# A change to a kernel

A Trainium2 kernel in raw Bass. Each change is traced through the code before it is run; then its result is given, and at the end why.

## The inputs

The reference program's inputs, by name, type and shape:

~~~text
x: float32 [8, 128, 256]
ctx_2048: float32 [8, 128, 256]
L0_attn_Wq: float32 [1024, 256]
L0_attn_Wk: float32 [2048, 256]
L0_attn_Wv: float32 [2048, 256]
L0_attn_Wb: float32 [16, 256]
L0_attn_Wa: float32 [8, 256]
L0_attn_Wg: float32 [1024, 256]
L0_attn_Wo: float32 [256, 1024]
L0_attn_A_log: float32 [8]
L0_attn_dt_bias: float32 [8]
L0_attn_conv_q: float32 [1024, 4]
L0_attn_conv_k: float32 [2048, 4]
L0_attn_conv_v: float32 [2048, 4]
L0_attn_o_norm_w: float32 [128]
L0_xattn_time_decay: float32 [256]
L0_xattn_time_first: float32 [256]
L0_ffn_gate_w: float32 [12, 256]
L0_ffn_w1: float32 [12, 32, 256]
L0_ffn_w2: float32 [12, 256, 32]
L0_ffn_w3: float32 [12, 32, 256]
~~~

## The kernel

This version passes the check below. Parts that the changes do not touch are left out, as marked.

~~~python
from contextlib import ExitStack
import numpy as np
import concourse.bass as bass
from concourse import mybir
ALU = mybir.AluOpType
ACT = mybir.ActivationFunctionType
AX = mybir.AxisListType.X
F32 = mybir.dt.float32
BF16 = mybir.dt.bfloat16
P = 128
B, L, C = 8, 128, 256
H, D, NH, TAPS = 8, 128, 2, 4
# ... lines 13 to 18 stand in the diff
CAP = -(-(B * L * 5) // (E_ * 4))
BIG = 1e30
KQ = 3 * P
UNITS = [(t, half) for half in range(2) for t in (1, 2, 0)] + [(t, half) for t in (3, 4) for half in range(2)]
NU = len(UNITS)
RING = 4
FEW = 3
class Signal:
    def __init__(self, sem, names, step=1, credit=0):
        self.sem, self.names, self.step, self.credit = sem, names, step, credit
        self.per = len(names) * step
        self.seen = 0
    def at(self, name, rnd=0):
        return (rnd + self.credit) * self.per + (self.names.index(name) + 1) * self.step
    def next(self, name):
        assert self.names[self.seen % len(self.names)] == name, (name, self.names[self.seen % len(self.names)])
        self.seen += 1
# ... lines 36 to 53 stand in the diff
FIRST_TENSOR_ORDER = ("0 1 2 3 4 5 dt0 dt1 dt2 6 ca cs 7 nrm 8 9 " + E_STEPS + " vt0 vt1 vt2 vt3").split()
class Ring:
    def __init__(self, banks, tiles, filled, emptied):
        self.banks, self.names, self.by, self.filled_sem = banks, [n for n, _ in tiles], dict(tiles), filled
        self.fills = Signal(filled, self.names)
        self.empties = {e: Signal(emptied[e], [n for n in self.names if self.by[n] == e], credit=1) for e in "VS"}
    def tile(self, name):
        return self.banks[self.names.index(name) % FEW]
    def emptied(self, name):
        return self.empties[self.by[name]]
# ... lines 64 to 68 left out
def rep(ap, axis, n):
    shape = list(ap.shape)
    assert shape[axis] == 1
    shape[axis] = n
    return ap.broadcast_to(shape)
def build(nc, x, ctxt, w_qkv, w_gate, conv_w, w_ba, w_o, a_log, dt_bias, o_norm, t_decay, t_first,
          gate_w, w13, w2, consts, masks, y_init, expand, out):
    with ExitStack() as ctx:
        scope = [ctx]
        def sb(name, shape, dt=F32):
            return scope[0].enter_context(nc.sbuf_tensor(name, shape, dt))
        def sem(name):
            return ctx.enter_context(nc.semaphore(name))
# ... lines 82 to 113 left out
        sq = sb("sq", [P, B, KQ])
        DT1 = sb("DT1", [P, B, KQ])
        vT = sb("vT", [P, B, 2 * L])
        Vn2 = [sb(f"Vn{i}", [P, CH, D]) for i in range(2)]
        xn = Vn2[0][:, :, :].rearrange("p c d -> p (c d)").rearrange("p (b c) -> p b c", b=B)
        baT = sq[:, :, :].rearrange("p b n -> p (b n)")[0:24, 0:B * L]
# ... lines 120 to 128 stand in the diff
        nr = sb("nr", [P, 24])
        rb = sb("rb", [P, CH])
        ri = sb("ri", [P, CH])
        rqs = [sb(f"rq{i}", [P, B]) for i in range(2)]
# ... lines 133 to 141 stand in the diff
        Xd = sb("Xd", [P, CH, 64])
        T32 = Xc
        T64 = sb("T64", [P, CH, 64])
        W1 = sb("W1", [P, B, D])
        R2 = sb("R2", [P, B, D])
# ... lines 147 to 171 left out
        xn2 = sb("xn2", [P, B, C])
        lg = [sb(f"lg{i}", [P, B, E_]) for i in range(8)]
        r8 = [sb(f"r8_{i}", [P, B]) for i in range(4)]
        tot = sb("tot", [P, 2 * B + 1, E_])
# ... lines 176 to 183 stand in the diff
        s_x = [Signal(sem(f"x_loaded_{i}"), ["x"], 16) for i in range(2)]
        s_first = Signal(sem("first_inputs_loaded"), ["constants", "w_ba"], 16)
        s_ld = Signal(sem("loaded"), ["inputs"], 16)
        N_LD = 9
        s_w = Signal(sem("projection_weights_loaded"), ["w"], 16)
        s_cw = Signal(sem("convolution_weights_loaded"), ["cw"], 16)
        s_wg = Signal(sem("gate_weights_loaded"), ["wg"], 16)
        s_pro = Signal(sem("projected"), [f"u{u}" for u in range(NU)])
        s_tap = Signal(sem("first_tap_done"), [f"u{u}" for u in range(NU)])
        s_cv = Signal(sem("convolution_step_done"), [f"u{u}_{s}" for u in range(NU) for s in (1, 2, 3)], credit=1)
        s_si = Signal(sem("silu_done"), [f"u{u}" for u in range(NU)], credit=1)
        prep = Ring(bank[0:3], PREP, sem("prep_tile_filled"), {"V": sem("vector_emptied_prep_tile"), "S": sem("scalar_emptied_prep_tile")})
        post = Ring(bank[3:6], SOLVE, sem("solve_tile_filled"), {"V": sem("vector_emptied_solve_tile"), "S": sem("scalar_emptied_solve_tile")})
        s_wo = Signal(sem("output_weights_loaded"), ["wo"], 16)
# ... lines 198 to 209 stand in the diff
        s_ms = Signal(sem("mean_square_ready"), ["0", "1"])
        s_rt = Signal(sem("root_ready"), ["rt"])
        s_c2 = Signal(sem("norm_chain"), ["ri", "rb", "rr", "rq"])
        s_c4 = Signal(sem("mean_square_chain"), ["s0", "m0", "s1", "m1", "r", "f"])
        s_ch = sem("vector_chain")
        PRE_D = (["var"] + ["xn" + str(b) for b in range(B)] + [f"xt{i}" for i in range(4)] + ["bparity", "gz", "gl"])
        s_preD = Signal(sem("vector_prologue"), PRE_D)
        s_preA = Signal(sem("scalar_prologue"), ["sdev", "ba0", "ba1", "sig", "gexp", "aexp"])
        s_preP = Signal(sem("tensor_prologue"), [f"xt{i}" for i in range(4)] + ["ba0", "ba1", "ba"])
        s_preG = Signal(sem("pool_prologue"), ["zero"])
# ... lines 220 to 224 left out
        s_pp = Signal(sem("tensor_epilogue"), POST_P)
# ... lines 226 to 228 left out
        s_pa = Signal(sem("scalar_epilogue"), POST_A)
# ... lines 230 to 237 left out
        s_out = Signal(sem("stored"), [f"{i}" for i in range(4)], 16)
        block = ctx.enter_context(nc.Block())
        @block.sync
        def _(sp):
            for i in range(2):
                sp.dma_start(xres[:, 4 * i:4 * i + 4, :], x[4 * i:4 * i + 4].rearrange("b l c -> l b c")).then_inc(s_x[i].next("x"), 16)
            first = [(cst[:, :, :], consts.rearrange("k p n -> p k n")[:, 0:6, :]), (wba[:, :, :], w_ba)]
            for (dst, src), name in zip(first, s_first.names):
                sp.dma_start(dst, src).then_inc(s_first.next(name), 16)
            loads = [(seg[:, :, :], consts.rearrange("k p n -> p k n")[:, 6:8, :]), (cm[:, :], masks),
# ... lines 248 to 250 left out
            def load_projection(h):
                src = w_qkv[bass.ds(h, 1)] if not isinstance(h, int) else w_qkv[h:h + 1]
                sp.dma_start(wq[:, :, :, :], src.rearrange("o p k t n -> (o p) k t n")).then_inc(s_w.next("w"), 16)
            def load_convolution(h):
                src = conv_w[bass.ds(h, 1)] if not isinstance(h, int) else conv_w[h:h + 1]
                sp.dma_start(cw[:, :, :], src.rearrange("o p t n -> (o p) t n")).then_inc(s_cw.next("cw"), 16)
            def load_gate(h):
                src = w_gate[bass.ds(h, 1)] if not isinstance(h, int) else w_gate[h:h + 1]
                sp.dma_start(wg[:, :, :], src.rearrange("o p k n -> (o p) k n")).then_inc(s_wg.next("wg"), 16)
            def load_out(h):
# ... lines 261 to 304 stand in the diff
            for dst, src in loads:
                sp.dma_start(dst, src).then_inc(s_ld.sem, 16)
            start_solve()
            sp.wait_ge(s_cv.sem, s_cv.at(f"u{NU - 1}_3", 0))
            load_projection(1)
            load_convolution(1)
            phase(0, 0, True)
            phase(1, 1, True)
            with sp.Fori(0, (H - 4) // 2) as i:
                phase(2 * i + 2, 0, True)
# ... lines 315 to 322 stand in the diff
            sp.dma_start(sW2[:, :, :], w2).then_inc(s_ctx.next("w2"), 16)
            for i in range(4):
                sp.wait_ge(s_pd.sem, s_pd.at(f"f{i}"))
                sp.dma_start(out[2 * i:2 * i + 2].rearrange("b l c -> l b c"), xres[:, 2 * i:2 * i + 2, :]).then_inc(s_out.next(str(i)), 16)
            sp.wait_ge(s_out.sem, s_out.at("3"))
        @block.gpsimd
        def _(pool):
# ... lines 330 to 335 stand in the diff
            g.memset(sel[:, 32:63], 0.0)
            g.memset(sel[:, 31:32], 1.0).then_inc(s_preG.next("zero"), 1)
            pool.wait_ge(s_ld.sem, 16 * N_LD)
            pool.wait_ge(s_preD.sem, s_preD.at("gl"))
            def decay_rows(h):
                hs = bass.ds(h, 1) if not isinstance(h, int) else slice(h, h + 1)
                g.tensor_tensor(Gb[:, :, :], rep(lower.rearrange("p (o l) -> p o l", o=1), 1, B), rep(gl[:, :, hs], 2, L), ALU.mult).then_inc(s_gb.next("gb"), 1)
            decay_rows(0)
# ... lines 344 to 349 stand in the diff
            g.memset(Bb[:, :, :, 0:1], 0.0).then_inc(s_pg.next("col0"), 1)
            for cc in range(KC):
                pool.wait_ge(s_pd.sem, s_pd.at(f"pmax{cc}"))
                g.tensor_tensor(d2[:, cc], kT2[:, cc], Pp[:, cc, :, 1:L + 1], ALU.subtract).then_inc(s_pg.next(f"d2{cc}"), 1)
# ... lines 354 to 360 left out
            g.tensor_tensor(d1[:, 0], d1[:, 0], d5[:, 0], ALU.add).then_inc(s_pg.next("num0"), 1)
# ... lines 362 to 366 left out
        def _(act):
# ... lines 368 to 393 left out
            def silu(u, h):
# ... lines 395 to 397 left out
                src = acc[:, u % RING, :, :]
                if t == 0:
                    dst = kq[:, bs, P:2 * P]
                elif t < 3:
                    dst = kq[:, bs, :].rearrange("p b (s l n) -> p b s l n", s=3, n=NH)[:, :, 0:3:2, :, t - 1]
                    src = src.rearrange("p b (s l) -> p b s l", s=2)
                else:
                    dst = vT[:, bs, :].rearrange("p b (l n) -> p b l n", n=NH)[:, :, :, t - 3]
# ... lines 406 to 410 left out
            def decay(name, h):
                act.wait_ge(prep.fills.sem, prep.fills.at(name, h))
                if name == "cs":
                    a(colsum[:, :], prep.tile("cs")[:, 0:P], ACT.Copy).then_inc(prep.emptied("cs").next("cs"), 1)
                    return
                if name == "dt2":
                    ps = prep.tile("dt2")[:, :].rearrange("p (b l) -> p b l", b=B)
                    a(DT2[:, :, 0:64], ps, ACT.Exp)
                    a(DT2[:, :, 64:192].rearrange("p b (l n) -> p b l n", n=NH),
                      rep(ps.rearrange("p b (l o) -> p b l o", o=1), 3, NH), ACT.Exp).then_inc(prep.emptied("dt2").next("dt2"), 1)
# ... lines 421 to 423 left out
                ps = prep.tile(name)[:, :].rearrange("p (b l) -> p b l", b=4)
# ... lines 425 to 427 left out
                a(DT1[:, bs, P:2 * P], ps, ACT.Exp).then_inc(prep.emptied(name).next(name), 1)
            def take(name, h, dst, func, rows=slice(0, P), split=4):
                act.wait_ge(post.fills.sem, post.fills.at(name, h))
                return a(dst, post.tile(name)[rows, :].rearrange("p (b d) -> p b d", b=split), func)
            def solve_step(name, h):
                k = int(name[-1]) if name[-1].isdigit() else 0
# ... lines 434 to 439 stand in the diff
                    take(name, h, T32[96:128, :, :], ACT.Copy, slice(96, 128), CH).then_inc(post.emptied(name).next(name), 1)
                elif name == "yd":
                    act.wait_ge(s_xc.sem, s_xc.at("xc", h))
                    for q in range(4):
                        r = slice(BLK * q, BLK * q + BLK)
                        ins = a(Yd[r, :, BLK * q:BLK * q + BLK], Yc[r, :, :], ACT.Copy)
                        if q < 2:
                            a(Xd[r, :, BLK * q:BLK * q + BLK], Xc[r, :, :], ACT.Copy)
                    ins.then_inc(s_yd.next("yd"), 1)
                elif name[:2] == "mt":
                    take(name, h, T64[64:128, 8 * k:8 * k + 8, :], ACT.Copy, slice(64, 128), 8).then_inc(post.emptied(name).next(name), 1)
                elif name[:2] in ("w1", "w2"):
                    W = W1 if name[:2] == "w1" else W2
                    take(name, h, W[:, bs, :], ACT.Copy).then_inc(post.emptied(name).next(name), 1)
                elif name[:2] == "sq":
                    take(f"o{k}", h, sqO[:, bs, :], ACT.Square).then_inc(s_so2.next(str(k)), 1)
                elif name == "rt":
                    act.wait_ge(s_ms.sem, s_ms.at("1", h))
                    a(f2[:, :], f1[:, :], ACT.Sqrt).then_inc(s_rt.next("rt"), 1)
# ... lines 459 to 472 stand in the diff
                            silu(int(step[1:]), h + 1)
                    elif step[:2] in ("dt", "cs"):
                        if new:
                            decay(step, h + 1)
                    elif step == "nr":
                        if new:
                            act.wait_ge(prep.emptied("nrm").sem, prep.emptied("nrm").at("nrm", h + 1))
                            a(nr[:, :], ss[:, :], ACT.Sqrt).then_inc(s_nr.next("nr"), 1)
# ... lines 481 to 494 stand in the diff
                act.wait_ge(s_pp.sem, s_pp.at(f"k{i}"))
                a(kT2[:, i // 2, 4:8, :], bank[i][:, :].rearrange("p (b l) -> p b l", b=4), ACT.Copy).then_inc(s_pa.next(f"k{i}"), 1)
            for i in range(4):
                cc, half = i // 2, i % 2
                act.wait_ge(s_pp.sem, s_pp.at(f"v{i}"))
                a(vT2[:, cc, 4 * half:4 * half + 4, :], bank[4 + i][:, :].rearrange("p (b l) -> p b l", b=4), ACT.Copy).then_inc(s_pa.next(f"v{i}"), 1)
            for cc in range(KC):
                for name, src, d in (("e1b", d1, "d1"), ("e2b", d2, None), ("e1", d3, "q1"), ("e2", d4, "q2")):
# ... lines 503 to 506 left out
                    a(src[:, cc], src[:, cc], ACT.Exp).then_inc(s_pa.next(f"{name}{cc}"), 1)
# ... lines 508 to 532 left out
        def _(dve):
            v = nc.vector
            tt, ts, stt = v.tensor_tensor, v.tensor_scalar, v.scalar_tensor_tensor
# ... lines 536 to 561 left out
            def gates():
# ... lines 563 to 570 left out
                zz, ez, ra, r2, po = sm
# ... lines 572 to 588 left out
            def conv(u, s, h):
# ... lines 590 to 594 left out
                ps = bank[6 + u % 2][:, :].rearrange("p (b l) -> p b l", b=4)
                w = acc[:, u % RING, :, s:L]
                stt(w, ps[:, :, 0:L - s], cw[:, t, 3 - s:4 - s], w, ALU.mult, ALU.add).then_inc(s_cv.next(f"u{u}_{s}"), 1)
            def prepare(name, h, par):
                rq, rq2, Vn, AM1, AM2 = rqs[par], rq2s[par], Vn2[par], AM1s[par], AM2s[par]
                if name == "rb":
                    dve.wait_ge(prep.fills.sem, prep.fills.at("nrm", h))
                    by_token = prep.tile("nrm")[:, 0:P].rearrange("p (g j) -> p j g", g=4)[:, 0:6, :]
                    ts(ss[:, :].rearrange("p (j g) -> p j g", g=4), by_token, 1e-24, None, ALU.max).then_inc(prep.emptied("nrm").next("nrm"), 1)
                    dve.wait_ge(prep.emptied("nrm").sem, prep.emptied("nrm").at("nrm", h))
# ... lines 605 to 608 left out
                    dve.wait_ge(s_c2.sem, s_c2.at("rb", h))
                elif name == "rq":
                    dve.wait_ge(s_nr.sem, s_nr.at("nr", h))
                    v.reciprocal(rq[:, :], nr[:, CH:24]).then_inc(s_c2.next("rr"), 1)
                    dve.wait_ge(s_c2.sem, s_c2.at("rr", h))
                    ts(rq[:, :], rq[:, :], float(D) ** -0.5, None, ALU.mult).then_inc(s_c2.next("rq"), 1)
                    dve.wait_ge(s_c2.sem, s_c2.at("rq", h))
                    stt(rq2[:, :], rq[:, :], 1.0 / D, rq[:, :], ALU.mult, ALU.mult)
                elif name[:2] == "e1":
                    b = int(name[3])
                    if b % 4 == 0:
                        n = f"dt{b // 4}"
                        dve.wait_ge(prep.emptied(n).sem, prep.emptied(n).at(n, h))
                    dve.wait_ge(prep.fills.sem, prep.fills.at(name, h))
                    stt(AM1[:, b, :], prep.tile(name)[:, 0:KQ], rb[:, b:b + 1], DT1[:, b, :], ALU.mult, ALU.mult).then_inc(prep.emptied(name).next(name), 1)
                elif name[:2] == "e2":
                    i = int(name[3])
                    if i == 0:
                        dve.wait_ge(prep.emptied("dt2").sem, prep.emptied("dt2").at("dt2", h))
                    dve.wait_ge(prep.fills.sem, prep.fills.at(name, h))
                    for k, b in enumerate((2 * i, 2 * i + 1)):
                        ins = stt(AM2[:, b, :], prep.tile(name)[:, 192 * k:192 * k + 192], rb[:, B + b:B + b + 1], DT2[:, b, :], ALU.mult, ALU.mult)
                    ins.then_inc(prep.emptied(name).next(name), 1)
                else:
                    i = int(name[2])
                    dve.wait_ge(prep.fills.sem, prep.fills.at(name, h))
# ... lines 635 to 662 stand in the diff
                    ts(Yd[64:96, :, 96:128], ps[64:96], -1.0, None, ALU.mult).then_inc(done, 1)
                elif name[:2] == "my":
                    ts(Yd[0:64, 8 * k:8 * k + 8, 64:128], post.tile(name)[0:64, :].rearrange("p (c n) -> p c n", c=8), -1.0, None, ALU.mult).then_inc(done, 1)
                elif name[:2] == "r2":
                    tt(R2[:, bs, :], Vn[:, B + 4 * k:B + 4 * k + 4, :], post.tile(name)[:, :].rearrange("p (b d) -> p b d", b=4), ALU.subtract).then_inc(done, 1)
                elif name[:2] == "wo":
                    for j in range(2):
                        xx = xres[:, 2 * k + j, :]
                        ins = stt(xx, post.tile(name)[:, C * j:C * j + C], f4[:, 2 * k + j:2 * k + j + 1], xx, ALU.mult, ALU.add)
                    ins.then_inc(done, 1)
                elif name[:2] == "ms":
                    dve.wait_ge(s_so2.sem, s_so2.at(str(k), h))
                    v.reduce_sum(f3[:, bs], sqO[:, bs, :], axis=AX).then_inc(s_c4.next(f"s{k}"), 1)
                    dve.wait_ge(s_c4.sem, s_c4.at(f"s{k}", h))
                    tt(f3[:, bs], f3[:, bs], rq2[:, bs], ALU.mult).then_inc(s_c4.next(f"m{k}"), 1)
                    dve.wait_ge(s_c4.sem, s_c4.at(f"m{k}", h))
                    ts(f1[:, bs], f3[:, bs], 1e-5, None, ALU.add).then_inc(s_ms.next(str(k)), 1)
                elif name == "rf":
                    dve.wait_ge(s_rt.sem, s_rt.at("rt", h))
                    v.reciprocal(f4[:, :], f2[:, :]).then_inc(s_c4.next("r"), 1)
                    dve.wait_ge(s_c4.sem, s_c4.at("r", h))
                    tt(f4[:, :], f4[:, :], rq[:, :], ALU.mult).then_inc(s_c4.next("f"), 1)
                    dve.wait_ge(s_c4.sem, s_c4.at("f", h))
                elif name[:2] == "on":
                    if k == 0:
                        dve.wait_ge(post.emptied("ga1").sem, post.emptied("ga1").at("ga1", h))
# ... lines 689 to 698 stand in the diff
                            f(k, h)
# ... lines 700 to 724 stand in the diff
                ins.then_inc(s_dpost, 1)
                dve.wait_ge(s_dpost, c2[0])
            def norm(var, sdevn, first):
                for b in range(B):
# ... lines 729 to 733 left out
                ts(rstd[:, :], mv[:, :, 1], 1e-5, None, ALU.add).then_inc(s_pd.next(var), 1)
                dve.wait_ge(s_pa.sem, s_pa.at(sdevn))
                ln(v.reciprocal(rstd[:, :], sdev[:, :]))
                for b in range(B):
                    ts(xn2[:, b, :], xres[:, b, :], mv[:, b, 0:1], rstd[:, b:b + 1], ALU.subtract, ALU.mult).then_inc(s_pd.next(f"{first}{b}"), 1)
            dve.wait_ge(post.emptied("wo3").sem, post.emptied("wo3").at("wo3", H - 1))
# ... lines 740 to 788 left out
            pr, e1_, o1, o2, p2, k1, k2, wt = [t[:, :, :] for t in lg]
# ... lines 790 to 836 left out
        def _(pe):
            mm = nc.tensor.matmul
            def carry(ps):
                mm(ps[:, 0:1], segb[:, 0, :], segb[:, 0, 0:1], start=True, stop=True)
# ... lines 841 to 876 left out
            def fill(ring, name, h):
                old, ago = ring.before(name)
                pe.wait_ge(ring.emptied(old).sem, ring.emptied(old).at(old, h - ago))
                return ring.tile(name)
            def prepare(name, h):
# ... lines 882 to 888 left out
                    pe.wait_ge(prep.emptied("cs").sem, prep.emptied("cs").at("cs", h))
# ... lines 890 to 893 left out
                ps = prep.tile(name) if name == "cs" else fill(prep, "cs" if name == "ca" else name, h)
# ... lines 895 to 923 left out
                if name != "ca":
                    ins.then_inc(prep.fills.next(name), 1)
            def made(name, h):
                s = post.emptied(name)
                pe.wait_ge(s.sem, s.at(name, h))
            def solve_step(name, h, par):
                k = int(name[-1]) if name[-1].isdigit() else 0
                AM1, AM2, Vn = AM1s[par], AM2s[par], Vn2[par]
# ... lines 932 to 937 stand in the diff
                    made("lt", h)
                elif name == "mt0":
                    made("ly", h)
                    pe.wait_ge(s_yd.sem, s_yd.at("yd", h))
                elif kind == "my":
# ... lines 943 to 954 left out
                elif kind == "ot":
                    made(f"o{k}", h)
                elif name == "wo0":
                    pe.wait_ge(s_wo.sem, s_wo.at("wo", h))
                    made("ot0", h)
# ... lines 960 to 966 stand in the diff
                        mm(o[32:64], c[0:32, 32:64], Xc[0:32, ch, :], start=True, stop=True, tile_position=(0, 32))
                        ins = mm(o[96:128], c[64:96, 96:128], Xc[64:96, ch, :], start=True, stop=True, tile_position=(64, 96))
                elif name == "ly":
                    carry(ps)
                    for ch in range(CH):
# ... lines 972 to 975 left out
                elif kind == "mt":
                    carry(ps)
                    for c in range(8):
                        ch = 8 * k + c
                        ins = mm(ps[64:128, 64 * c:64 * c + 64], dg(par, ch)[0:64, 64:128], Xd[0:64, ch, :], start=True, stop=True, tile_position=(0, 64))
                elif kind == "my":
                    carry(ps)
                    for c in range(8):
                        ch = 8 * k + c
# ... lines 985 to 989 left out
                else:
                    for c in range(4):
# ... lines 992 to 1000 left out
                        elif kind == "w2":
                            ins = mm(o, Yd[:, B + b, :], R2[:, b, :], start=True, stop=True)
                        elif kind == "ot":
                            ins = tr(o, On[:, b, :])
                        else:
# ... lines 1006 to 1030 stand in the diff
                        b = 4 * (i % 2) + k
                        ready(b)
                        ins = tr(bank[bk + i][:, P * k:P * k + P], src[:, b, P * (i // 2):P * (i // 2) + P])
                    ins.then_inc(s_pp.next(f"{name}{i}"), 1)
            pe.wait_ge(post.emptied("wo3").sem, post.emptied("wo3").at("wo3", H - 1))
# ... lines 1036 to 1098 left out
def kernel(x, ctx_2048, L0_attn_Wq, L0_attn_Wk, L0_attn_Wv, L0_attn_Wb, L0_attn_Wa, L0_attn_Wg, L0_attn_Wo, L0_attn_A_log,
# ... lines 1100 to 1103 left out
    def rows(a):
# ... lines 1105 to 1108 left out
    cq, ck, cv = (np.asarray(w).reshape(-1, H, D, TAPS) for w in (L0_attn_conv_q, L0_attn_conv_k, L0_attn_conv_v))
    w5 = np.concatenate([wq, wk, wv])
    c5 = np.concatenate([cq, ck, cv])
    s, i = np.arange(P)[:, None], np.arange(P)[None, :]
    consts = np.stack([s == i, s < i, s <= i, s >= 0 * i, s <= i // 2, s <= 64 + i // 2, s > i // 2, s > 64 + i // 2]).astype(np.float32)
# ... lines 1114 to 1121 stand in the diff
        "w_qkv": w5.reshape(5, H, D, KC, P).transpose(1, 4, 3, 0, 2),
        "w_gate": np.asarray(L0_attn_Wg).reshape(H, D, KC, P).transpose(0, 3, 2, 1),
        "conv_w": c5.transpose(1, 2, 0, 3),
        "w_ba": rows(np.concatenate([np.asarray(L0_attn_Wb), np.asarray(L0_attn_Wa)])),
        "w_o": np.asarray(L0_attn_Wo).T.reshape(H, D, C),
# ... lines 1127 to 1135 left out
    ins, args = {}, []
# ... lines 1137 to 1144 left out
~~~

## The check

Each version is built for the chip and then run in the instruction-level simulator with its race detector on. The run must end, and the outputs must be finite and agree with the reference within bounds. A version can fail by a data race, a semaphore race, a deadlock, NaN or inf, wrong values, a read of memory that it has not written, or a refusal by the build. The simulator fills memory that was never written with NaN and refuses most reads of bytes that still belong to an earlier tile.

## Change 1, to the kernel above

~~~diff
--- before.py
+++ after.py
@@ -13,6 +13,8 @@
 KC = C // P
 CH = 2 * B
 BLK = 32
+SUB = 16
+NB = P // SUB
 E_, F_ = 12, 32
 HID = E_ * F_
 HT = HID // P
@@ -36,18 +38,17 @@
         return self.sem
 PREP = ([("dt0", "S"), ("dt1", "S"), ("dt2", "S"), ("cs", "S"), ("nrm", "V")]
         + [(n, "V") for i in range(4) for n in (f"e1_{2 * i}", f"e1_{2 * i + 1}", f"e2_{i}")] + [(f"vt{i}", "V") for i in range(4)])
-SOLVE = ([("ga0", "S"), ("ga1", "S"), ("lt", "S"), ("ly", "V"), ("mt0", "S"), ("mt1", "S"), ("my0", "V"), ("my1", "V")]
+SOLVE = ([("ga0", "S"), ("ga1", "S"), ("ta", "S"), ("tb", "V"), ("lt", "S"), ("ly", "V"), ("mt0", "S"), ("mt1", "S"), ("my0", "V"), ("my1", "V")]
          + [("w1_0", "S"), ("w1_1", "S"), ("r2_0", "V"), ("r2_1", "V"), ("w2_0", "S"), ("w2_1", "S")]
          + [("o0", "V"), ("o1", "V"), ("ot0", "S"), ("ot1", "S")] + [(f"wo{i}", "V") for i in range(4)])
-SCALAR_ORDER = ("+0 yd +1 ga0 ga1 lt +2 -0 +3 mt0 mt1 +4 -1 -2 q0 w1_0 +5 w1_1 -3 w2_0 +6 w2_1 dt0 dt1 dt2 -4 +7 -5 "
-                "q1 sq0 cs sq1 +8 -6 rt nr +9 ot0 ot1 -7 -8 -9").split()
-VECTOR_ORDER = ("xc u u u u u s u s s u u s s s u s s ly s s s u u s s s u s my0 u u s s u s s my1 r2_0 s s s s u u s "
-                "r2_1 s s s u s s s s s s s s s u u s s s on0 ms0 u s s s s u u s s on1 ms1 s s s s s s s u s s rb "
-                "e1_0 s u u s u s e1_1 s e2_0 s s s e1_2 e1_3 s e2_1 e1_4 u u e1_5 e2_2 u rf rq wo0 e1_6 wo1 e1_7 "
-                "e2_3 vt0 vt1 vt2 wo2 vt3 wo3").split()
-TENSOR_ORDER = ("0 1 ga0 ga1 lt 2 dt0 ly dt1 3 4 mt0 dt2 mt1 my0 my1 5 w1_0 w1_1 r2_0 6 r2_1 w2_0 w2_1 o0 o1 7 ca 8 "
-                "cs nrm e1_0 e1_1 ot0 e2_0 e1_2 ot1 e1_3 9 e2_1 e1_4 e1_5 e2_2 e1_6 wo0 wo1 e1_7 e2_3 wo2 vt0 wo3 vt1 "
-                "vt2 vt3").split()
+SCALAR_ORDER = ("+0 +1 -0 ga0 +2 -1 ga1 +3 -2 q0 dt0 +4 -3 dt1 dt2 +5 -4 +6 -5 q1 +7 -6 cs +8 -7 +9 -8 -9 ta nr yd lt "
+                "mt0 mt1 w1_0 w1_1 w2_0 w2_1 sq0 sq1 rt ot0 ot1").split()
+VECTOR_ORDER = ("u u u u u u u u u u u u u u u s u s s u s s u s s u s s u s s u s s u s s u s s u s s u s s u s s u "
+                "s s u s s s s s u xa u tb xc rb e1_0 e1_1 ly e2_0 e1_2 e1_3 e2_1 my0 e1_4 my1 e1_5 rq e2_2 e1_6 r2_0 "
+                "e1_7 r2_1 e2_3 vt0 vt1 vt2 on0 ms0 vt3 on1 ms1 rf wo0 wo1 wo2 wo3").split()
+TENSOR_ORDER = ("0 1 2 ga0 dt0 3 ga1 dt1 4 5 dt2 6 ca 7 cs 8 nrm 9 ta tb e1_0 lt e1_1 ly e2_0 e1_2 mt0 e1_3 mt1 e2_1 "
+                "my0 e1_4 my1 e1_5 w1_0 e2_2 w1_1 e1_6 r2_0 e1_7 r2_1 e2_3 w2_0 vt0 w2_1 vt1 o0 vt2 o1 vt3 ot0 ot1 "
+                "wo0 wo1 wo2 wo3").split()
 E_STEPS = " ".join(f"e1_{2 * i} e1_{2 * i + 1} e2_{i}" for i in range(4))
 FIRST_SCALAR_ORDER = "+0 +1 +2 -0 +3 -1 +4 -2 q0 +5 -3 -4 -5 q1 +6 dt0 dt1 dt2 cs +7 nr -6 +8 -7 +9 -8 -9".split()
 FIRST_VECTOR_ORDER = ("u " * 24 + "rb rq " + "u " * 6 + E_STEPS + " vt0 vt1 vt2 vt3").split()
@@ -120,9 +121,10 @@
         stepT = sq[:, :, :].rearrange("p b n -> p (b n)")[0:16, B * L:(1 + NH) * B * L]
         Gb = sb("Gb", [P, B, L])
         DT2 = sb("DT2", [P, B, 192])
-        AM1s = [sb(f"AM1_{i}", [P, B, KQ]) for i in range(2)]
-        AM2z = [sb(f"AM2_{i}", [P, B, 2 * P]) for i in range(2)]
-        AM2s = [t[:, :, 64:2 * P] for t in AM2z]
+        AMs = [sb(f"AM_{i}", [P, B, 5 * P]) for i in range(2)]
+        AM1s = [t[:, :, 0:KQ] for t in AMs]
+        AM2z = [t[:, :, KQ:5 * P] for t in AMs]
+        AM2s = [t[:, :, KQ + 64:5 * P] for t in AMs]
         sel = sb("sel", [P, 63])
         colsum = sb("colsum", [P, P])
         ss = sb("ss", [P, 24])
@@ -133,9 +135,10 @@
         rq2s = [sb(f"rq2_{i}", [P, B]) for i in range(2)]
         wo = sb("wo", [P, C])
         oTh = sb("oTh", [P, B * L])
-        Bl = sb("Bl", [P, BLK, BLK])
-        Yl = sb("Yl", [P, 16, BLK])
-        tmp = sb("tmp", [P, 16 * BLK])
+        Bl = sb("Bl", [P, SUB, SUB])
+        Yl = sb("Yl", [P, SUB, SUB])
+        tmp = sb("tmp", [P, SUB * SUB // 4])
+        T16 = sb("T16", [P, CH, BLK])
         Yc = sb("Yc", [P, CH, BLK])
         Xc = sb("Xc", [P, CH, BLK])
         Yd = sb("Yd", [P, CH, P])
@@ -176,8 +179,8 @@
         h3 = sb("h3", [P, 2, 512])
         wT = sb("wT", [E_, B * L])
         G = sb("G", [P, HT, B * L])
-        blocks = nc.dram_tensor("blocks", (4 * CH, BLK, BLK), F32, kind="Internal").ap()
-        solved = nc.dram_tensor("solved", (P, 16, BLK), F32, kind="Internal").ap()
+        blocks = nc.dram_tensor("blocks", (NB * CH, SUB, SUB), F32, kind="Internal").ap()
+        solved = nc.dram_tensor("solved", (NB * CH, SUB, SUB), F32, kind="Internal").ap()
         bank = [ctx.enter_context(nc.psum_tensor(f"bank{i}", [P, 512], F32)) for i in range(8)]
         def dg(par, ch):
             return AM1s[par][:, ch, 0:P] if ch < B else AM2s[par][:, ch - B, 64:192]
@@ -198,12 +201,14 @@
         s_sq = Signal(sem("squares_ready"), ["0", "1"])
         s_gb = Signal(sem("decay_rows_ready"), ["gb"])
         s_yi = Signal(sem("solve_started_from_identity"), ["yi"], 16)
-        s_sc = Signal(sem("blocks_in_dram"), [f"{q}{c}" for q in range(4) for c in range(2)], 16)
-        s_bl = Signal(sem("blocks_gathered"), ["0", "1"], 16)
+        s_sc = Signal(sem("blocks_in_dram"), [f"{c}{q}" for c in range(2) for q in range(NB)], 16)
+        s_bl = Signal(sem("blocks_gathered"), ["b"], 16)
         s_sd = Signal(sem("solved_in_dram"), ["y"], 16)
-        s_so = Signal(sem("solve_step_done"), [f"{k}{o}" for k in range(BLK - 1) for o in "ms"])
-        s_yc = Signal(sem("inverse_blocks_scattered"), [f"{i}" for i in range(8)], 16)
-        s_xc = Signal(sem("blocks_transposed"), ["xc"])
+        s_so = Signal(sem("solve_step_done"), [f"{k}{o}" for k in range(SUB - 1) for o in "ms"])
+        s_yc = Signal(sem("inverse_blocks_scattered"), [f"{q}" for q in range(NB)], 16)
+        s_xa = Signal(sem("solved_blocks_transposed"), ["xa"])
+        s_xc = Signal(sem("merged_blocks_transposed"), ["xc"])
+        s_z = Signal(sem("upper_blocks_zeroed"), ["z"], credit=1)
         s_yd = Signal(sem("diagonal_blocks_placed"), ["yd"])
         s_nr = Signal(sem("norms_ready"), ["nr"])
         s_so2 = Signal(sem("output_squares_ready"), ["0", "1"])
@@ -261,44 +266,40 @@
                 src = w_o[bass.ds(h, 1)] if not isinstance(h, int) else w_o[h:h + 1]
                 sp.dma_start(wo[:, :], src.rearrange("o p n -> (o p) n")).then_inc(s_wo.next("wo"), 16)
             def gather(h, par):
-                AM1, AM2 = AM1s[par], AM2s[par]
-                sp.wait_ge(prep.emptied("e2_3").sem, prep.emptied("e2_3").at("e2_3", h))
-                for q in range(4):
-                    r = slice(BLK * q, BLK * q + BLK)
-                    for c in range(2):
-                        src = AM1[r, :, BLK * q:BLK * q + BLK] if c == 0 else AM2[r, :, 64 + BLK * q:96 + BLK * q]
+                AM = AMs[par][:, :, :].rearrange("p b (c n) -> p b c n", n=P)
+                for c, name in enumerate(("e1_7", "e2_3")):
+                    sp.wait_ge(prep.emptied(name).sem, prep.emptied(name).at(name, h))
+                    for q in range(NB):
+                        r = slice(SUB * q, SUB * q + SUB)
                         dst = blocks[CH * q + B * c:CH * q + B * c + B].rearrange("b k i -> k b i")
-                        sp.dma_start(dst, src).then_inc(s_sc.next(f"{q}{c}"), 16)
-                sp.wait_ge(s_sc.sem, s_sc.at("31", h))
-                for par in range(2):
-                    sp.dma_start(Bl[64 * par:64 * par + 64, :, :], blocks[:, :, :]).then_inc(s_bl.next(str(par)), 16)
+                        sp.dma_start(dst, AM[r, :, 4 * c, r]).then_inc(s_sc.next(f"{c}{q}"), 16)
+                sp.wait_ge(s_sc.sem, s_sc.at(f"1{NB - 1}", h))
+                sp.dma_start(Bl[:, :, :], blocks[:, :, :]).then_inc(s_bl.next("b"), 16)
             def start_solve():
                 sp.dma_start(Yl[:, :, :], y_init).then_inc(s_yi.next("yi"), 16)
-            def scatter(h, loads, more=True):
-                sp.wait_ge(s_so.sem, s_so.at(f"{BLK - 2}s", h))
+            def scatter(h, loads, more):
+                sp.wait_ge(s_so.sem, s_so.at(f"{SUB - 2}s", h))
                 sp.dma_start(solved[:, :, :], Yl[:, :, :]).then_inc(s_sd.next("y"), 16)
+                sp.wait_ge(s_z.sem, s_z.at("z", h - 1))
+                sp.wait_ge(s_sd.sem, s_sd.at("y", h))
+                for q in range(NB):
+                    dst = Yc[SUB * q:SUB * q + SUB, :, SUB * (q % 2):SUB * (q % 2) + SUB]
+                    sp.dma_start(dst, solved[CH * q:CH * q + CH].rearrange("c r i -> r c i")).then_inc(s_yc.next(str(q)), 16)
+                if more:
+                    start_solve()
                 if loads:
                     sp.wait_ge(s_pro.sem, s_pro.at(f"u{NU - 1}", h + 1))
                     load_projection(h + 2)
-                sp.wait_ge(s_sd.sem, s_sd.at("y", h))
-                if more:
-                    start_solve()
-                for q in range(4):
-                    for par in range(2):
-                        p0 = par * 64 + q * CH
-                        dst = Yc[BLK * q + par:BLK * q + BLK:2, :, :]
-                        sp.dma_start(dst, solved[p0:p0 + CH].rearrange("c r i -> r c i")).then_inc(s_yc.next(str(2 * q + par)), 16)
-                if loads:
                     sp.wait_ge(s_cv.sem, s_cv.at(f"u{NU - 1}_3", h + 1))
                     load_convolution(h + 2)
             def phase(h, par, loads):
                 gather(h, par)
                 if not (isinstance(h, int) and h == 0):
-                    if not (isinstance(h, int) and h == 1):
-                        sp.wait_ge(post.fills.sem, post.fills.at("wo3", h - 2))
-                    load_out(h - 1)
                     sp.wait_ge(post.fills.sem, post.fills.at("ga1", h - 1))
                 load_gate(h)
+                if not (isinstance(h, int) and h == 0):
+                    sp.wait_ge(post.fills.sem, post.fills.at("wo3", h - 1))
+                load_out(h)
                 scatter(h, loads, not (isinstance(h, int) and h == H - 1))
             load_projection(0)
             load_convolution(0)
@@ -315,8 +316,6 @@
                 phase(2 * i + 3, 1, True)
             phase(H - 2, 0, False)
             phase(H - 1, 1, False)
-            sp.wait_ge(post.fills.sem, post.fills.at("wo3", H - 2))
-            load_out(H - 1)
             sp.wait_ge(post.fills.sem, post.fills.at("wo3", H - 1))
             sp.dma_start(ctk[:, :, :], ctxt.rearrange("b l c -> l b c")).then_inc(s_ctx.next("ctx"), 16)
             sp.dma_start(sW13[:, :, :, :], w13).then_inc(s_ctx.next("w13"), 16)
@@ -330,6 +329,8 @@
             g = nc.gpsimd
             g.memset(Yd[:, :, :], 0.0)
             g.memset(Xd[:, :, :], 0.0)
+            g.memset(T16[:, :, :], 0.0)
+            g.memset(Yc[:, :, :], 0.0).then_inc(s_z.sem, s_z.per)
             for padded in AM2z:
                 g.memset(padded[:, :, 0:64], 0.0)
             g.memset(sel[:, 0:31], 0.0)
@@ -344,6 +345,9 @@
             with pool.Fori(0, H - 1) as h:
                 pool.wait_ge(prep.fills.sem, prep.fills.at("dt2", h))
                 decay_rows(h + 1)
+                pool.wait_ge(post.fills.sem, post.fills.at("ly", h))
+                pool.wait_ge(s_yd.sem, s_yd.at("yd", h))
+                g.tensor_tensor(Yc[:, :, SUB:BLK], T16[:, :, SUB:BLK], T16[:, :, SUB:BLK], ALU.add).then_inc(s_z.next("z"), 1)
             pool.wait_ge(post.fills.sem, post.fills.at("wo3", H - 1))
             g.memset(Pp[:, :, :, 0:1], -1e38)
             g.memset(Aa[:, :, :, 0:1], 0.0)
@@ -434,6 +438,9 @@
                 bs = slice(4 * k, 4 * k + 4)
                 if name[:2] == "ga":
                     take(name, h, gate[:, bs, :], ACT.Silu).then_inc(post.emptied(name).next(name), 1)
+                elif name == "ta":
+                    act.wait_ge(post.fills.sem, post.fills.at(name, h))
+                    a(T16[:, :, 0:SUB], post.tile(name)[:, 0:CH * SUB].rearrange("p (c n) -> p c n", c=CH), ACT.Copy).then_inc(post.emptied(name).next(name), 1)
                 elif name == "lt":
                     act.wait_ge(s_yd.sem, s_yd.at("yd", h))
                     take(name, h, T32[32:64, :, :], ACT.Copy, slice(32, 64), CH)
@@ -459,14 +466,14 @@
                 elif name[:2] == "ot":
                     act.wait_ge(post.fills.sem, post.fills.at(name, h))
                     a(oTh[:, 512 * k:512 * k + 512], post.tile(name)[:, :], ACT.Copy, scale=onw[:, 0:1]).then_inc(post.emptied(name).next(name), 1)
-            def phase(h, now, old, new):
+            def phase(h, now, new):
                 if new:
                     act.wait_ge(s_cw.sem, s_cw.at("cw", h + 1))
-                for step in SCALAR_ORDER if now or old else FIRST_SCALAR_ORDER:
+                for step in SCALAR_ORDER if now else FIRST_SCALAR_ORDER:
                     if step[0] == "+":
                         if new:
                             tap(int(step[1:]), h + 1)
-                            if step == "+1" and not (now or old):
+                            if step == "+1" and not now:
                                 gates()
                     elif step[0] == "-":
                         if new:
@@ -481,14 +488,12 @@
                     elif step[0] == "q":
                         if new:
                             squares(int(step[1:]), h + 1)
-                    elif old:
-                        solve_step(step, h - 1)
-            phase(-1, False, False, True)
-            phase(0, True, False, True)
-            with act.Fori(1, H - 1) as h:
-                phase(h, True, True, True)
-            phase(H - 1, True, True, False)
-            phase(H, False, True, False)
+                    elif now:
+                        solve_step(step, h)
+            phase(-1, False, True)
+            with act.Fori(0, H - 1) as h:
+                phase(h, True, True)
+            phase(H - 1, True, False)
             act.wait_ge(s_pd.sem, s_pd.at("var2"))
             a(sdev[:, :], rstd[:, :], ACT.Sqrt).then_inc(s_pa.next("sdev2"), 1)
             for i in (1, 3):
@@ -635,28 +640,37 @@
                     tt(Vn[:, 4 * i:4 * i + 4, :], prep.tile(name)[:, :].rearrange("p (c d) -> p c d", c=4),
                        rep(nr[:, 4 * i:4 * i + 4].rearrange("p (c o) -> p c o", o=1), 2, D), ALU.mult).then_inc(prep.emptied(name).next(name), 1)
             def substitute(k, h):
-                rows, cols = k // 2 + 1, BLK - 1 - k
+                rows, cols = k + 1, SUB - 1 - k
                 if k == 0:
                     dve.wait_ge(s_yi.sem, s_yi.at("yi", h))
-                    dve.wait_ge(s_bl.sem, s_bl.at("1", h))
+                    dve.wait_ge(s_bl.sem, s_bl.at("b", h))
                 else:
                     dve.wait_ge(s_so.sem, s_so.at(f"{k - 1}s", h))
                 t = tmp[:, 0:rows * cols].rearrange("p (r i) -> p r i", r=rows)
-                tt(t, rep(Yl[:, 0:rows, k:k + 1], 2, cols), rep(Bl[:, k:k + 1, k + 1:BLK], 1, rows), ALU.mult).then_inc(s_so.next(f"{k}m"), 1)
+                tt(t, rep(Yl[:, 0:rows, k:k + 1], 2, cols), rep(Bl[:, k:k + 1, k + 1:SUB], 1, rows), ALU.mult).then_inc(s_so.next(f"{k}m"), 1)
             def subtract(k, h):
-                rows, cols = k // 2 + 1, BLK - 1 - k
+                rows, cols = k + 1, SUB - 1 - k
                 t = tmp[:, 0:rows * cols].rearrange("p (r i) -> p r i", r=rows)
                 dve.wait_ge(s_so.sem, s_so.at(f"{k}m", h))
-                y = Yl[:, 0:rows, k + 1:BLK]
+                y = Yl[:, 0:rows, k + 1:SUB]
                 tt(y, y, t, ALU.subtract).then_inc(s_so.next(f"{k}s"), 1)
             def solve_step(name, h, par):
                 rq, rq2, Vn = rqs[par], rq2s[par], Vn2[par]
                 k = int(name[-1]) if name[-1].isdigit() else 0
                 bs = slice(4 * k, 4 * k + 4)
-                if name[:2] in ("ly", "my", "r2", "wo"):
+                if name[:2] in ("tb", "ly", "my", "r2", "wo"):
                     dve.wait_ge(post.fills.sem, post.fills.at(name, h))
                     done = post.emptied(name).next(name)
-                if name == "ly":
+                if name == "xa":
+                    dve.wait_ge(s_yc.sem, s_yc.at(str(NB - 1), h))
+                    v.transpose(Xc[:, :, :].rearrange("p c n -> p (c n)"), Yc[:, :, :].rearrange("p c n -> p (c n)")).then_inc(s_xa.next("xa"), 1)
+                elif name == "tb":
+                    y = Yc[:, :, SUB:BLK]
+                    tt(y, y, post.tile(name)[:, 0:CH * SUB].rearrange("p (c n) -> p c n", c=CH), ALU.subtract).then_inc(done, 1)
+                elif name == "xc":
+                    dve.wait_ge(post.emptied("tb").sem, post.emptied("tb").at("tb", h))
+                    v.transpose(Xc[:, :, :].rearrange("p c n -> p (c n)"), Yc[:, :, :].rearrange("p c n -> p (c n)")).then_inc(s_xc.next("xc"), 1)
+                elif name == "ly":
                     ps = post.tile("ly")[:, :].rearrange("p (c n) -> p c n", c=CH)
                     ts(Yd[0:32, :, 32:64], ps[0:32], -1.0, None, ALU.mult)
                     ts(Xd[32:64, :, 0:32], ps[32:64], -1.0, None, ALU.mult)
@@ -689,10 +703,10 @@
                     dve.wait_ge(s_so2.sem, s_so2.at(str(k), h))
                     tt(On[:, bs, :], post.tile(f"o{k}")[:, :].rearrange("p (b d) -> p b d", b=4), gate[:, bs, :],
                        ALU.mult).then_inc(post.emptied(f"o{k}").next(f"o{k}"), 1)
-            def phase(h, par, now, old, new):
+            def phase(h, par, now, new):
                 steps = [(u, s) for u in range(NU) for s in (1, 2, 3)] if new else []
-                rounds = [(f, k) for k in range(BLK - 1) for f in (substitute, subtract)] if now else []
-                for step in VECTOR_ORDER if now or old else FIRST_VECTOR_ORDER:
+                rounds = [(f, k) for k in range(SUB - 1) for f in (substitute, subtract)] if now else []
+                for step in VECTOR_ORDER if now else FIRST_VECTOR_ORDER:
                     if step == "s":
                         if rounds:
                             f, k = rounds.pop(0)
@@ -700,25 +714,20 @@
                     elif step == "u":
                         if steps:
                             conv(*steps.pop(0), h + 1)
-                            if len(steps) == 3 * NU - 6 and not (now or old):
+                            if len(steps) == 3 * NU - 6 and not now:
                                 gates()
                     elif step[:2] in ("rb", "rq", "e1", "e2", "vt"):
                         if new:
                             prepare(step, h + 1, 1 - par)
-                    elif step == "xc":
-                        if old:
-                            dve.wait_ge(s_yc.sem, s_yc.at("7", h - 1))
-                            v.transpose(Xc[:, :, :].rearrange("p c n -> p (c n)"), Yc[:, :, :].rearrange("p c n -> p (c n)")).then_inc(s_xc.next("xc"), 1)
-                    elif old:
-                        solve_step(step, h - 1, 1 - par)
+                    elif now:
+                        solve_step(step, h, par)
                 assert not steps and not rounds
-            phase(-1, 1, False, False, True)
-            phase(0, 0, True, False, True)
+            phase(-1, 1, False, True)
+            phase(0, 0, True, True)
             with dve.Fori(0, (H - 2) // 2) as i:
-                phase(2 * i + 1, 1, True, True, True)
-                phase(2 * i + 2, 0, True, True, True)
-            phase(H - 1, 1, True, True, False)
-            phase(H, 0, False, True, False)
+                phase(2 * i + 1, 1, True, True)
+                phase(2 * i + 2, 0, True, True)
+            phase(H - 1, 1, True, False)
             c2 = [0]
             def ln(ins):
                 c2[0] += 1
@@ -932,6 +941,10 @@
                 kind = name[:2]
                 if name == "ga0":
                     pe.wait_ge(s_wg.sem, s_wg.at("wg", h))
+                elif name == "ta":
+                    pe.wait_ge(s_xa.sem, s_xa.at("xa", h))
+                elif name == "tb":
+                    made("ta", h)
                 elif name == "lt":
                     pe.wait_ge(s_xc.sem, s_xc.at("xc", h))
                 elif name == "ly":
@@ -960,7 +973,14 @@
                 elif name == "wo2":
                     made("ot1", h)
                 ps = fill(post, name, h)
-                if name == "lt":
+                if name in ("ta", "tb"):
+                    carry(ps)
+                    for ch in range(CH):
+                        for q in range(4):
+                            r = slice(BLK * q, BLK * q + BLK)
+                            lhs, rhs = (dg(par, ch)[r, r], Xc[r, ch, 0:SUB]) if name == "ta" else (T16[r, ch, :], Yc[r, ch, SUB:BLK])
+                            ins = mm(ps[r, SUB * ch:SUB * ch + SUB], lhs, rhs, start=True, stop=True, tile_position=(BLK * q, BLK * q))
+                elif name == "lt":
                     carry(ps)
                     for ch in range(CH):
                         o, c = ps[:, BLK * ch:BLK * ch + BLK], dg(par, ch)
@@ -1006,25 +1026,24 @@
                             mm(o, AM1[:, b, P:2 * P], W1[:, b, :], start=True, stop=False)
                             ins = mm(o, AM2z[par][:, b, 0:P], W2[:, b, :], start=False, stop=True)
                 ins.then_inc(post.fills.next(name), 1)
-            def phase(h, par, now, old, new):
-                for step in TENSOR_ORDER if now or old else FIRST_TENSOR_ORDER:
+            def phase(h, par, now, new):
+                for step in TENSOR_ORDER if now else FIRST_TENSOR_ORDER:
                     if step.isdigit():
                         if new:
                             project(int(step), h + 1)
-                            if step == "1" and not (now or old):
+                            if step == "1" and not now:
                                 gates()
                     elif step in prep.names or step == "ca":
                         if new:
                             prepare(step, h + 1)
-                    elif old:
-                        solve_step(step, h - 1, 1 - par)
-            phase(-1, 1, False, False, True)
-            phase(0, 0, True, False, True)
+                    elif now:
+                        solve_step(step, h, par)
+            phase(-1, 1, False, True)
+            phase(0, 0, True, True)
             with pe.Fori(0, (H - 2) // 2) as i:
-                phase(2 * i + 1, 1, True, True, True)
-                phase(2 * i + 2, 0, True, True, True)
-            phase(H - 1, 1, True, True, False)
-            phase(H, 0, False, True, False)
+                phase(2 * i + 1, 1, True, True)
+                phase(2 * i + 2, 0, True, True)
+            phase(H - 1, 1, True, False)
             def transposes(name, src, bk, ready):
                 for i in range(4):
                     for k in range(4):
@@ -1114,8 +1133,7 @@
     masks = np.zeros((P, 40), np.float32)
     masks[:, 0] = np.arange(P) % 2
     masks[:, 8:8 + E_] = E_ - np.arange(E_)
-    r = np.arange(16)
-    y_init = np.stack([2 * r[:, None] + par == np.arange(BLK)[None, :] for par in range(2)]).repeat(64, 0).astype(np.float32)
+    y_init = np.broadcast_to(np.eye(SUB, dtype=np.float32), (P, SUB, SUB))
     expand = (np.arange(HID)[None, :] // F_ == np.arange(E_)[:, None]).reshape(E_, HT, P).astype(np.float32)
     arrays = {
         "x": x, "ctx": ctx_2048,
~~~

### Trace

1. The hunks, in order.
- Constants: `SUB = 16`, `NB = 8`.
- SOLVE gains `ta` (S) and `tb` (V), going from 22 to 24 tiles. The three order strings are rewritten.
- `AMs` [P,8,640] replaces the AM1 and AM2 tensors, with AP views.
- `Bl`, `Yl` and `tmp` shrink; `T16` [P,16,32] is new.
- DRAM `blocks` and `solved` become (128,16,16).
- Semaphores: the name lists of `s_sc`, `s_bl` and `s_so` change, and `s_xc`'s semaphore is renamed; `s_xa` and `s_z` are new.
- SP: gather, scatter and phase are reordered; the trailing load_out is removed.
- Pool: memsets of T16 and Yc, plus a re-zeroing of `Yc[:, :, SUB:BLK]` per head.
- ACT, DVE, PE: `ta`, `xa`, `tb`, `xc`; the solve of head h runs in phase h, and the `old` phase is gone.
- `y_init` becomes a broadcast identity.

2. Views. `AM2s` is columns 448:640, width 192. `dg` for ch>=B takes 64:192 of that, so AM columns 512:640, which is c index 4 at n=128. Gather's `AM[r, :, 4 * c, r]` gives indices 0 and 4: the right matrices, shape [16,8,16], matching `blocks[...]` as "k b i". Rows CH*q+ch run 0..127, filling Bl's 128 partitions.

3. Substitution. Y starts as the identity and Y[:, i] -= Y[:, k]·B[k, i] for i>k. Row r of Y is nonzero in column k only for r<=k, so `rows = k + 1` suffices. The product (k+1)(15-k) peaks at 8·8=64 for k=7, and `tmp` holds 256/4=64. At k=14: 15 rows, 1 column. There are 30 rounds. VECTOR_ORDER's s tokens are 1, then twelve pairs, then 5: 30. Its u tokens are 15+12+3=30=3·NU. The closing assert holds.

4. Merge algebra. Does `tb` dirty rows 16-31? Before it, Yc per 32-block is [[Y11,0],[0,Y22]]. `xa` gives Xc columns 0:16 = [Y11ᵀ;0]. `ta` yields dgᵀ times that = [(Y11B11)ᵀ;(Y11B12)ᵀ], stored in T16 columns 0:16; columns 16:32 are zero by memset. `tb` computes T16ᵀ·[0;Y22] = [Y11B12Y22;0]. Subtracting leaves Y22 intact and makes the upper block −Y11B12Y22, the correct inverse.

5. PSUM use of ta and tb. Output `ps[r, 16ch:16ch+16]` reaches column 256 of 512. Tile (32q,32q) matches the operand and output start partitions. Four row tiles write one bank, but in four different quadrants; the Trainium skill's PSUM page reports the measured error for different row tiles in one bank × quadrant, while quoting a vendor guide that warns by bank. The existing `lt` already mixes row tiles (0,..) and (64,..) in one bank, so this is the same form of access. Every matmul has start=True with no accumulation, so cleared bits do no harm. DVE's `tb` subtract has only one PSUM input.

6. Stale Yc: does head h+1 find zeros in the upper blocks? `s_z` has credit 1: the memset raises it to 1, and `s_z.at("z", -1)` = 1. Pool's trip h=0 raises it to 2, which scatter(1) awaits; trip 6 makes 8, which scatter(7) awaits. Pool writes only after `ly` (h) is filled and `yd` is done, which follow `xc` and `tb`, so all printed readers are finished. T16's upper half, once zeroed, has no other writer. The lower-left blocks stay zero.

7. Pool reading T16 that Pool itself set: the cores are not mutually ordered. But there is a chain: Yc memset → SP wait on s_z → DMA → xa → ta → ... → ly → Pool wait. ACT's first T16 write follows by the same chain.

8. Xc (also T32). xa(h+1) overwrites what lt, ly and yd used for head h. DVE executed `ly` after its fill, PE's ly awaited `made("lt")`, and ACT's lt follows yd. For xc over xa's data: DVE has waited for tb's fill, which is later on PE than ta.

9. DMA buffers. Bl(h+1) is written after e2_3(h+1), later on DVE than all rounds of head h. `solved` is rewritten after xa(h) awaited s_yc's full 128. `start_solve` follows the wait on s_sd, so Yl is already drained. `s_sc.at("17")` demands all sixteen DMAs (256), so partial counts cannot pass it.

10. The gather of c=0 starts after e1_7 while DVE may be writing e2_3 into the same tensor. Bytes: gather reads columns 0:128, e2 writes 448:640. They are disjoint, although interleaved across b; no true overlap exists.

11. Ring orders. S tiles in SCALAR_ORDER: ga0 ga1 ta lt mt0 mt1 w1 w2 ot, equal to SOLVE's S list. V: tb ly my r2 on wo, equal too. PE follows SOLVE exactly. Prep V order: rb, e1_0 e1_1 e2_0 … e2_3, vt0..vt3, matching PREP. Wrap: 24 tiles over 3 banks, so ga0(h+1) reuses wo1(h)'s bank, whose emptying follows on1(h); this also protects `gate`.

12. Deadlock. SP phase h waits on e2_3(h), ga1(h-1) and wo3(h-1), all of phase h-1; wo0(h) needs load_out(h), issued before scatter. Scatter issues its DMAs before waiting for u9_3(h+1), whose last u follows xa on DVE, so xa is not starved. ACT `nr` needs rb, which follows xc and tb; ta stands ahead of nr. PE lt needs xc, before rb; ACT yd and lt follow. mt0 awaits ly; on DVE ly precedes e2_0. DVE's on0 precedes vt3, and PE's vt3 needs only vt0 emptied. rt awaits ms1, before rf on DVE. Pool's decay_rows(h+1) precedes its wait on ly(h), so dt0 in phase h is fed. No cycle appears.

13. Parity and trips. Head h+1 is prepared into 1-par and solved next phase with par. e1_0(h+2) overwrites AMs[par] after on1(h) saw o1 filled. DVE and PE: 0, 1..6, 7; SP: 0, 1, 2..5, 6, 7; ACT: 0..6, 7. `load_out(h)` follows wo3(h-1), so eight loads serve eight heads.

14. Space. Bl drops 3072 bytes, Yl 1024, tmp 1792; T16 adds 2048: a net decrease. Any hidden use of tmp or Bl elsewhere is not printed.

15. Weighing: no fault found. The riskiest new access is the scatter into Yc beside the retained upper blocks; `sp.wait_ge(s_z.sem, s_z.at("z", h - 1))` closes it. The forecast is a pass, with residual risk in the early gather and the order strings.

Verdict before the run: it passes the check (chance of passing: 80 in 100).

### Result

The version passed the check.

## Why change 1 passed

A near version deadlocked:

~~~text
DeadlockException: Deadlock detected!
simulate(): machine quiescent with 18 timeline(s) still parked — deadlock:
  core 0 I-1242: parked on SemWait { wait: SyncWait { sync_type: semaphore, id: 108, ant_name: Some("first_tap_done"), wait_mode: sem_ge_imm, wait_value: Some(19), wait_reg: None }, receive_overhead_ns: 7 }
  core 0 I-2973: parked on SemWait { wait: SyncWait { sync_type: semaphore, id: 126, ant_name: Some("solved_blocks_transposed"), wait_mode: sem_ge_imm, wait_value: Some(1), wait_reg: None }, receive_overhead_ns: 12 }
[cut]
~~~

From that version to this one:

~~~diff
--- before.py
+++ after.py
@@ -42,10 +42,10 @@
          + [("w1_0", "S"), ("w1_1", "S"), ("r2_0", "V"), ("r2_1", "V"), ("w2_0", "S"), ("w2_1", "S")]
          + [("o0", "V"), ("o1", "V"), ("ot0", "S"), ("ot1", "S")] + [(f"wo{i}", "V") for i in range(4)])
-SCALAR_ORDER = ("+0 +1 -0 ga0 +2 -1 ga1 +3 -2 q0 dt0 +4 -3 dt1 dt2 +5 -4 +6 -5 q1 +7 -6 cs ta +8 -7 +9 -8 yd nr -9 lt "
+SCALAR_ORDER = ("+0 +1 -0 ga0 +2 -1 ga1 +3 -2 q0 dt0 +4 -3 dt1 dt2 +5 -4 +6 -5 q1 +7 -6 cs +8 -7 +9 -8 -9 ta nr yd lt "
                 "mt0 mt1 w1_0 w1_1 w2_0 w2_1 sq0 sq1 rt ot0 ot1").split()
 VECTOR_ORDER = ("u u u u u u u u u u u u u u u s u s s u s s u s s u s s u s s u s s u s s u s s u s s u s s u s s u "
                 "s s u s s s s s u xa u tb xc rb e1_0 e1_1 ly e2_0 e1_2 e1_3 e2_1 my0 e1_4 my1 e1_5 rq e2_2 e1_6 r2_0 "
                 "e1_7 r2_1 e2_3 vt0 vt1 vt2 on0 ms0 vt3 on1 ms1 rf wo0 wo1 wo2 wo3").split()
-TENSOR_ORDER = ("0 1 2 ga0 dt0 3 ga1 dt1 4 5 dt2 6 ca 7 cs 8 ta nrm 9 tb e1_0 lt e1_1 ly e2_0 e1_2 mt0 e1_3 mt1 e2_1 "
+TENSOR_ORDER = ("0 1 2 ga0 dt0 3 ga1 dt1 4 5 dt2 6 ca 7 cs 8 nrm 9 ta tb e1_0 lt e1_1 ly e2_0 e1_2 mt0 e1_3 mt1 e2_1 "
                 "my0 e1_4 my1 e1_5 w1_0 e2_2 w1_1 e1_6 r2_0 e1_7 r2_1 e2_3 w2_0 vt0 w2_1 vt1 o0 vt2 o1 vt3 ot0 ot1 "
                 "wo0 wo1 wo2 wo3").split()
@@ -348,5 +348,5 @@
                 pool.wait_ge(post.fills.sem, post.fills.at("ly", h))
                 pool.wait_ge(s_yd.sem, s_yd.at("yd", h))
-                g.memset(Yc[:, :, SUB:BLK], 0.0).then_inc(s_z.next("z"), 1)
+                g.tensor_tensor(Yc[:, :, SUB:BLK], T16[:, :, SUB:BLK], T16[:, :, SUB:BLK], ALU.add).then_inc(s_z.next("z"), 1)
             pool.wait_ge(post.fills.sem, post.fills.at("wo3", H - 1))
             g.memset(Pp[:, :, :, 0:1], -1e38)
~~~

The near version's fault was putting `ta` too early in the in-order streams. `ta` on PE waits for `s_xa`, raised by DVE's `xa`. In VECTOR_ORDER 29 of the 30 `u` steps stand before `xa`, so only `u9_3` follows it. DVE must therefore pass `u8_1` and `u9_1`, which need ACT's `+8` and `+9` and, through them, PE's projections 8 and 9.

The near version had ACT `cs ta +8 -7 +9` and PE `8 ta nrm 9`. The message shows `first_tap_done` awaited at 19, which is 1·10 + 9: `u8` of head 1, likely DVE's conv. It also shows `solved_blocks_transposed` awaited at 1, PE's `ta` of head 0. ACT was likely parked at `ta`, ahead of `+8`. So `ta` needed `xa`, `xa` needed `u8`'s conv, and that needed `+8` behind `ta`. PE alone would have closed a second cycle at `9` (not run).

The passing orders `+8 -7 +9 -8 -9 ta` and `8 nrm 9 ta tb` put every tap and projection ahead of `ta`. `-9` may wait on `u9_3`, which DVE issues after `xa` and before `tb`, so it needs nothing from `ta`. The rule comes from the code's order strings and the message; conv's own wait lines are left out.

On a chip. No chip run of this version is shown, and a pass in the simulator leaves that open.

The trace in hindsight. The forecast was right. Step 12 decided it, but only in part: it cleared `xa` against SP's waits and ordered `ta` before `nr`, yet never followed `xa` back through the `u` steps to `+8`, `+9` and projections 8, 9, the edge on which the near version hung. Step 15 placed the main risk in the scatter into `Yc`, which it held closed by the `s_z` wait, though it left some in the order strings. The counts recompute: 30 `s`, 30 `u`, 24 SOLVE tiles, the solve ring's first bank, `bank[3]`, shared by `ga0` and `wo1`, `s_z` reaching 8. Steps 11 and 12 rest partly on left-out lines: `ring.before` and the waits in conv, tap and silu. The pass settles, in the simulator, step 10's early gather and the new orders.

To carry over. When a step that waits on another engine is moved within hand-written per-engine order strings, list what that engine must issue before its signal, and check that each engine's share of it stands ahead of the moved step.
